# A change to a kernel

A Trainium2 kernel in raw Bass. Each change is traced through the code before it is run; then its result is given, and at the end why.

## The inputs

From the reference program:

~~~python
kernel_name = 'mk_seq_postln_d2_jaxref_r8_2ad373'
~~~

The reference program's inputs, by name, type and shape:

~~~text
L0_attn_x: float32 [1, 1024, 256]
L0_attn_Wq: float32 [16, 256, 16]
L0_attn_bq: float32 [16, 16]
L0_attn_Wk: float32 [16, 256, 16]
L0_attn_bk: float32 [16, 16]
L0_attn_Wv: float32 [16, 256, 16]
L0_attn_bv: float32 [16, 16]
L0_attn_Wo: float32 [256, 256]
L0_attn_bo: float32 [256]
L0_ffn_w_router: float32 [8, 256]
L0_ffn_wg: float32 [8, 128, 256]
L0_ffn_wu: float32 [8, 128, 256]
L0_ffn_wd: float32 [8, 256, 128]
L0_ffn_sw_gate: float32 [512, 256]
L0_ffn_sw_up: float32 [512, 256]
L0_ffn_sw_down: float32 [256, 512]
L0_ffn_gate_w: float32 [1, 256]
L1_attn_wq: float32 [256, 256]
L1_attn_wk: float32 [256, 256]
L1_attn_wv: float32 [256, 256]
L1_attn_wo: float32 [256, 256]
L1_ffn_Wg: float32 [256, 4]
L1_ffn_bg: float32 [4]
L1_ffn_W1: float32 [4, 256, 1024]
L1_ffn_W2: float32 [4, 1024, 256]
~~~

## The kernel

This version passes the check below. Parts that the changes do not touch are left out, as marked.

~~~python
from contextlib import ExitStack
import numpy as np
import concourse.bass as bass
from concourse import mybir
F32 = mybir.dt.float32
F32R = mybir.dt.float32r
BF16 = mybir.dt.bfloat16
ALU = mybir.AluOpType
ACT = mybir.ActivationFunctionType
AX = mybir.AxisListType
P = 128
T = 1024
D = 256
H = 16
HD = D // H
NT = T // P
KD = D // P
HALF = 512
# ... lines 19 to 27 left out
CAP = T // E1
MT1 = H1 // P
C_ID, C_CM, C_CMT, C_T8, C_T4, C_IOTA, C_SLOT, C_TRI, C_END = 0, 128, 256, 384, 448, 464, 720, 722, 850
ROWS = 3 * HD
SIDE = P // 2
# ... lines 33 to 39 stand in the diff
        self.nc, self.numbers = nc, []
    def __call__(self, name):
        sem = self.enter_context(self.nc.semaphore(name))
        self.numbers.append(sem.num)
        return sem
    def clear(self):
# ... lines 46 to 48 left out
        with self.nc.Block() as block:
            @block.sync
            def _(sp):
                for start, end in zip(starts, ends):
                    sp.sem_clear(range(start, end))
def product(pe, out, lhs, rhs, first, last):
    (lh, ll), (rh, rl) = lhs, rhs
    pe.matmul(out, lh, rl, start=first, stop=False, skip_group_check=True)
    pe.matmul(out, ll, rh, start=False, stop=False, skip_group_check=True)
    return pe.matmul(out, lh, rh, start=False, stop=last, skip_group_check=True)
def load_and_split(nc, mem, dram):
    with ExitStack() as ctx:
        sem = lambda name: mem["semaphore"](name)
# ... lines 62 to 65 left out
        x_high, w_high, low_done, preset = sem("x_high"), sem("w_high"), sem("low_done"), sem("preset")
        block = ctx.enter_context(nc.Block())
        @block.sync
        def _(sp):
            for k in range(KD):
                sp.dma_start(x_raw[:, k, :], dram["x_t"][:, k, :]).then_inc(x_in[k], 16)
            for n in range(2):
                sp.dma_start(w_raw[:, 2 * n:2 * n + 2, :], dram["w_attn"][:, 2 * n:2 * n + 2, :]).then_inc(w_in[n], 16)
            sp.dma_start(mem["consts"][:, :], dram["consts"]).then_inc(consts_in, 16)
            sp.dma_start(mem["bias_qk"][:, :], dram["bias_qk"]).then_inc(rest_in, 16)
            sp.dma_start(mem["bias_v"][:, :], dram["bias_v"].broadcast_to([P, D])).then_inc(rest_in, 16)
            sp.dma_start(mem["bias_o"][:, :], dram["bias_o"].broadcast_to([P, D])).then_inc(rest_in, 16)
            sp.dma_start(mem["bias_g"][:, :], dram["bias_g"].broadcast_to([P, E1])).then_inc(rest_in, 16)
            sp.wait_ge(rest_in, 16 * 4)
        @block.scalar
        def _(act):
            for k in range(KD):
                act.wait_ge(x_in[k], 16)
                act.activation(mem["xt_h"][:, k, :], x_raw[:, k, :], ACT.Copy).then_inc(x_high, 1)
            for n in range(2):
                w = slice(2 * n, 2 * n + 2)
                act.wait_ge(w_in[n], 16)
                act.activation(mem["wa_h"][:, w, :], w_raw[:, w, :], ACT.Copy).then_inc(w_high, 1)
        @block.gpsimd
        def _(pool):
            for side in range(2):
                rows = slice(side * SIDE + 32, (side + 1) * SIDE)
                pool.memset(mem["k_stack"][rows, :, :].bitcast(F32), 1.0).then_inc(preset, 1)
                pool.memset(mem["q_stack"][rows, :, :].bitcast(F32), 0.0).then_inc(preset, 1)
# ... lines 95 to 100 stand in the diff
                dve.wait_ge(x_high, k + 1)
                dve.tensor_tensor(mem["xt_l"][:, k, :], x_raw[:, k, :], mem["xt_h"][:, k, :].bitcast(F32),
                                  ALU.subtract).then_inc(low_done, 1)
            for n in range(2):
                w = slice(2 * n, 2 * n + 2)
# ... lines 106 to 112 stand in the diff
    causal, rope = layer == 0, layer == 1
# ... lines 114 to 120 stand in the diff
    def first_query(kt):
        return kt * P if causal else 0
    def query_tile(s):
        return NT - 1 - s % NT
    def keys_end(qt):
        return (qt + 1) * P if causal else T
# ... lines 127 to 130 left out
    with ExitStack() as ctx:
        sem = lambda name: mem["semaphore"](f"{name}_{layer}")
        sb = lambda name, shape, dt=F32: ctx.enter_context(nc.sbuf_tensor(f"{name}_{layer}", shape, dt))
        probs = sb("probs", [P, 4, T])
        part_rows = sb("part_rows", [P, 4, T], F32R)
# ... lines 136 to 146 stand in the diff
        written = [sem(f"written{m}") for m in range(2 * KD)]
        loaded = [sem(f"loaded{j}") for j in range(4)]
        max_loaded = [sem(f"max_loaded{j}") for j in range(4)]
# ... lines 150 to 158 stand in the diff
        def stack(name, h, rows):
            side, slot = h % 4 // 2, h % 2
# ... lines 161 to 166 stand in the diff
                t, m, _ = units[2 * g]
                rows, high, low = slice(m * P, (m + 1) * P), parts[:, g % 2, 0, :].bitcast(F32), parts[:, g % 2, 1, :].bitcast(F32)
                sp.wait_ge(low_ready, 2 * g + 2)
                sp.dma_start(scratch[t][rows, 0, :], high).then_inc(written[g], 16)
                sp.dma_start(scratch[t][rows, 1, :], high if t == "q" else low).then_inc(written[g], 16)
                sp.dma_start(scratch[t][rows, 2, :], low if t == "q" else high).then_inc(written[g], 16)
            def load_stacks(h):
                for name, t in (("q_stack", "q"), ("k_stack", "k")):
                    src = scratch[t][h * HD:(h + 1) * HD, :, :].rearrange("d l t -> (d l) t")
                    sp.dma_start(stack(name, h, slice(0, ROWS)).bitcast(F32), src).then_inc(loaded[h % 4], 16)
            def load_max(h):
                sp.wait_ge(max_ready, h + 1)
                for i in range(4):
                    dst = stack("q_stack", h, slice(TOP, SIDE)).bitcast(F32).rearrange("l (t i c) -> l t i c", i=4, c=32)[:, :, i, :]
                    sp.dma_start(dst, max_rows[32 * i:32 * i + 2 * NT, h % 2, :]).then_inc(max_loaded[h % 4], 16)
            if rope:
                sp.dma_start(tables, dram["rope"]).then_inc(extra_in, 16)
            else:
                sp.dma_start(mem["x"][:, :, :], dram["x_tok"]).then_inc(extra_in, 16)
            write_parts(0)
            write_parts(1)
            sp.wait_ge(written[0], 48)
            sp.wait_ge(written[1], 48)
            for h in range(4):
                load_stacks(h)
            write_parts(2)
            write_parts(3)
            load_max(0)
# ... lines 195 to 231 stand in the diff
                h, qt = s // NT, query_tile(s)
                parts_of = pieces(0, keys_end(qt))
                if n >= len(parts_of):
                    return
                a, b = parts_of[n]
                if n == 0:
                    if s % NT == 0:
                        pe.wait_ge(loaded[h % 4], 32 * (h // 4 + 1))
                    if s >= 2:
                        pe.wait_ge(scores_free, s - 1)
                mm = pe.matmul(scores_bank(s, a, b), stack("q_stack", h, slice(0, TOP))[:, qt * P:(qt + 1) * P],
                               stack("k_stack", h, slice(0, TOP))[:, a:b], start=True, stop=True)
                if n == len(parts_of) - 1:
                    mm.then_inc(scores_ready, 1)
            def transposed_scores(t, n):
                h, kt, at = t // NT, t % NT, st_number(t) + n
# ... lines 248 to 254 left out
                pe.matmul(bank(at % 3, 0, b - a), stack("k_stack", h, slice(0, SIDE))[:, kt * P:(kt + 1) * P],
                          stack("q_stack", h, slice(0, SIDE))[:, a:b], start=True, stop=True).then_inc(st_ready, 1)
            def times_v(t):
                h, kt = t // NT, t % NT
                first = kt if causal else 0
                if kt == 0 and h:
                    pe.wait_ge(sums_out, h)
                pe.wait_ge(exp_done, st_number(t + 1))
                if causal:
                    pe.wait_ge(masked, t + 1)
                for c in range(QUADS):
                    out = bank(7, h % 2 * (T // QUADS) + first * STRIP, (NT - first) * STRIP)
                    cols = probs[:, t % 4, :].rearrange("p (i c x) -> p c i x", c=QUADS, x=STRIP)[:, c, first:, :]
                    mm = pe.matmul(out[c * 2 * HD:(c + 1) * 2 * HD, :], v_ones[:, h, kt, :], cols,
# ... lines 269 to 289 stand in the diff
                    if t + 2 * NT < H * NT:
                        scores(t + 2 * NT, n)
# ... lines 292 to 299 stand in the diff
                g = u // 2
                act.wait_ge(unit_out, u + 1)
                if g >= 2 and n == 0:
# ... lines 303 to 313 stand in the diff
                    act.wait_ge(st_ready, at + 1)
                    act.activation(probs[:, t % 4, a:b], bank(at % 3, 0, b - a), ACT.Exp).then_inc(exp_done, 1)
# ... lines 316 to 322 stand in the diff
            act.wait_ge(written[3], 48)
            for t in range(H * NT):
# ... lines 325 to 331 stand in the diff
                g, n = u // 2, u % 2
                high, low = [parts[:, g % 2, l, n * HALF:(n + 1) * HALF] for l in range(2)]
                pool.wait_ge(high_ready, u + 1)
                pool.tensor_tensor(low, flat[:, u % 2, :], high.bitcast(F32), ALU.subtract).then_inc(low_ready, 1)
# ... lines 336 to 368 stand in the diff
                t, m, n = units[u]
# ... lines 370 to 376 stand in the diff
                    dve.tensor_scalar(dst, src, bias, scale, ALU.add, ALU.mult).then_inc(unit_out, 1)
                else:
                    cols = slice(n * HALF, (n + 1) * HALF)
                    if u == 0:
# ... lines 381 to 387 stand in the diff
                    dve.tensor_tensor(dst, dst, turned[:, u % 2, :], ALU.add).then_inc(unit_out, 1)
# ... lines 389 to 395 stand in the diff
                end = keys_end(qt)
                dve.wait_ge(scores_ready, s + 1)
                if causal:
                    dve.tensor_tensor_reduce(masked_scores[:, s % 2, 0:end], scores_bank(s, 0, end), mem["wide_mask"][:, T - end:T], 1.0, MASKED,
                                             ALU.add, ALU.max, row_max[:, h % 2, qt:qt + 1]).then_inc(scores_free, 1)
                else:
                    dve.tensor_reduce(row_max[:, h % 2, qt:qt + 1], scores_bank(s, 0, end), AX.X, ALU.max).then_inc(scores_free, 1)
            def finish_max(h):
                high, low = mem["max_parts"][:, 0:NT], mem["max_parts"][:, NT:2 * NT]
                dve.wait_ge(scores_free, (h + 1) * NT)
                dve.tensor_scalar(high, row_max[:, h % 2, :], -1.0, None, ALU.mult).then_inc(fin, 1)
                dve.wait_ge(fin, 2 * h + 1)
                dve.scalar_tensor_tensor(out=low, in0=row_max[:, h % 2, :], scalar=-1.0, in1=high.bitcast(F32),
                                         op0=ALU.mult, op1=ALU.subtract).then_inc(fin, 1)
                dve.wait_ge(fin, 2 * h + 2)
# ... lines 411 to 511 stand in the diff
    return borrowed(mem, 0, 2 * CW).rearrange("p (b c) -> p b c", b=2), borrowed(mem, 2 * CW, KD * NR0)
def experts_memory(mem):
    return borrowed(mem, 0, 2 * KD * H1).rearrange("p (b c) -> p b c", b=2), borrowed(mem, 2 * KD * H1, KD * E1)
class NormStage:
    def __init__(self, nc, ctx, mem, name, last=False):
        self.mem, self.last, self.count = mem, last, 0
        sb = lambda n, shape: ctx.enter_context(nc.sbuf_tensor(f"{n}_{name}", shape, F32))
        sem = lambda n: mem["semaphore"](f"{n}_{name}")
# ... lines 520 to 522 left out
        self.normed, self.turned, self.high, self.low = sem("normed"), sem("x_turned"), sem("xt_high"), sem("xt_low")
    def bank(self, n):
        return self.mem["ps"][:, (4 + n) * HALF:(5 + n) * HALF]
    def statistics(self, dve, t):
        self.count = norm_statistics(dve, self.stats, self.mv, self.mem["x"][:, t, :], t, self.step, self.count)
    def scalar(self, act):
        act.wait_ge(self.step, 2 * NT)
        act.activation(self.std[:, :], self.mv[:, :, 1], ACT.Sqrt, bias=self.mem["eps"][:, :]).then_inc(self.std_ready, 1)
        if not self.last:
            for n in range(4):
                k, g = n % 2, n // 2
                act.wait_ge(self.turned, n + 1)
                act.activation(self.mem["xt_h"][:, k, g * HALF:(g + 1) * HALF], self.bank(n), ACT.Copy).then_inc(self.high, 1)
    def tensor(self, pe):
        for n in range(4):
            k, g = n % 2, n // 2
            pe.wait_ge(self.normed, 4 * (g + 1))
            for t in range(4):
                mm = pe.transpose(self.bank(n)[:, t * P:(t + 1) * P], self.mem["x"][:, 4 * g + t, k * P:(k + 1) * P],
                                  self.mem["consts"][:, C_ID:C_ID + P])
            mm.then_inc(self.turned, 1)
    def vector(self, dve):
        x = self.mem["x"]
        dve.wait_ge(self.std_ready, 1)
        dve.reciprocal(self.rstd[:, :], self.std[:, :]).then_inc(self.rstd_ready, 1)
        dve.wait_ge(self.rstd_ready, 1)
        for t in range(NT):
            dve.tensor_scalar(x[:, t, :], x[:, t, :], self.mv[:, t, 0:1], self.rstd[:, t:t + 1],
                              ALU.subtract, ALU.mult).then_inc(self.normed, 1)
        if not self.last:
            for n in range(4):
                k, g = n % 2, n // 2
                dve.wait_ge(self.high, n + 1)
                xh = self.mem["xt_h"][:, k, g * HALF:(g + 1) * HALF]
                dve.tensor_tensor(self.mem["xt_l"][:, k, g * HALF:(g + 1) * HALF], self.bank(n), xh.bitcast(F32),
                                  ALU.subtract).then_inc(self.low, 1)
class Router:
    def __init__(self, nc, ctx, mem, name, columns, turned_bank, out, by_expert):
        self.mem, self.e, self.out, self.by_expert = mem, columns, out, by_expert
        self.rows = [mem["ps"][0:columns, (turned_bank + n) * HALF:(turned_bank + n + 1) * HALF] for n in range(2)]
        sb = lambda n, shape, dt=F32: ctx.enter_context(nc.sbuf_tensor(f"{n}_{name}", shape, dt))
        sem = lambda n: mem["semaphore"](f"{n}_{name}")
        self.high, self.low = sb("r_h", [P, KD * columns], F32R), sb("r_l", [P, KD * columns], F32R)
        self.high_ready, self.low_ready = sem("r_high"), sem("r_low")
        self.product_ready, self.product_out, self.logits_ready = sem("r_product"), sem("r_product_out"), sem("logits_ready")
    def products(self, pe):
        pe.wait_ge(self.low_ready, 1)
        for n in range(2):
            cols = slice(n * HALF, (n + 1) * HALF)
            for k in range(KD):
                r = slice(k * self.e, (k + 1) * self.e)
                mm = product(pe, self.rows[n], (self.high[:, r], self.low[:, r]),
                             (self.mem["xt_h"][:, k, cols], self.mem["xt_l"][:, k, cols]), k == 0, k == KD - 1)
            mm.then_inc(self.product_ready, 1)
    def turn(self, pe):
        for t in range(NT):
            if t % 4 == 0:
                pe.wait_ge(self.product_out, t // 4 + 1)
            mm = pe.transpose(self.out[:, t * self.e:(t + 1) * self.e], self.by_expert[:, t * P:(t + 1) * P],
                              self.mem["consts"][0:self.e, C_ID:C_ID + self.e])
        mm.then_inc(self.logits_ready, 1)
    def vector(self, dve, raw):
        dve.wait_ge(self.high_ready, 1)
        dve.tensor_tensor(self.low[:, :], raw, self.high[:, :].bitcast(F32), ALU.subtract).then_inc(self.low_ready, 1)
# ... lines 587 to 590 left out
class TopTwo:
    def __init__(self, nc, ctx, mem, name, experts, tri):
        self.mem, self.e, self.tri = mem, experts, tri
        sb = lambda n, shape: ctx.enter_context(nc.sbuf_tensor(f"{n}_{name}", shape, F32))
        sem = lambda n: mem["semaphore"](f"{n}_{name}")
# ... lines 596 to 602 left out
    def scalar(self, act):
        act.wait_ge(self.shift_ready, 1)
        act.activation(self.expd[:, :, :], self.shifted[:, :, :], ACT.Exp).then_inc(self.exp_ready, 1)
    def vector(self, dve):
        e, step = self.e, self.step
        flat = lambda a: a[:, :, :].rearrange("p t (e j) -> p t e j", j=e)
# ... lines 609 to 634 left out
def mixture_0(nc, mem, dram):
    ps, x, xt = mem["ps"], mem["x"], (mem["xt_h"], mem["xt_l"])
    with ExitStack() as ctx:
        sem = lambda name: mem["semaphore"](f"{name}_m0")
        sb = lambda name, shape, dt=F32: ctx.enter_context(nc.sbuf_tensor(f"{name}_m0", shape, dt))
        raw, r_raw = chunks_memory(mem)
# ... lines 641 to 656 left out
        norm = NormStage(nc, ctx, mem, "m0")
        block = ctx.enter_context(nc.Block())
        G, U = 0, 2
        def bank(b):
            return ps[:, b * HALF:(b + 1) * HALF]
# ... lines 662 to 664 left out
        def _(sp):
            sp.dma_start(w_next[:, :, :], dram["w_attn"][:, 4:10, :]).then_inc(next_in, 16)
            with sp.Fori(0, CH // 2 - 1) as i:
                for b in range(2):
                    sp.wait_ge(dn_low, i * 2 + (b + 1))
                    sp.dma_start(raw[:, b, :], dram["w_chunks0"][bass.ds(i * 2 + (b + 2), 1), :, :]
                                 .rearrange("c p n -> (c p) n")).then_inc(loaded[b], 16)
        @block.gpsimd
        def _(pool):
            def low(c, b, w, high, done):
                pool.wait_ge(high, c + 1)
                pool.tensor_tensor(w_l[:, b, w], raw[:, b, w], w_h[:, b, w].bitcast(F32), ALU.subtract).then_inc(done, 1)
            low(0, 0, UPW, up_high, up_low)
            with pool.Fori(0, CH // 2 - 1) as i:
                for b in range(2):
                    low(i * 2 + (b + 1), 1 - b, UPW, up_high, up_low)
                    low(i * 2 + b, b, DNW, dn_high, dn_low)
            low(CH - 1, 1, UPW, up_high, up_low)
            low(CH - 2, 0, DNW, dn_high, dn_low)
            low(CH - 1, 1, DNW, dn_high, dn_low)
            pool.wait_ge(next_high, 1)
            pool.tensor_tensor(mem["wa_l"][:, 4:10, :], w_next[:, :, :], mem["wa_h"][:, 4:10, :].bitcast(F32), ALU.subtract
                               ).then_inc(next_low, 1)
# ... lines 688 to 816 left out
def mixture_1(nc, mem, dram):
    ps, x, consts = mem["ps"], mem["x"], mem["consts"]
# ... lines 819 to 821 left out
    with ExitStack() as ctx:
        sem = lambda name: mem["semaphore"](f"{name}_m1")
        sb = lambda name, shape, dt=F32: ctx.enter_context(nc.sbuf_tensor(f"{name}_m1", shape, dt))
        raw, r_raw = experts_memory(mem)
# ... lines 826 to 833 left out
        before = sb("before", [P, NT, T], BF16)
# ... lines 835 to 847 left out
        preset, logits_out = sem("preset"), sem("logits_out")
# ... lines 849 to 857 left out
        back_ready, added, stored = sem("back_ready"), sem("added"), sem("stored")
        router = Router(nc, ctx, mem, "m1", E1, 2, ps[:, 0:NT * E1], score_row[0:E1, :])
        top = TopTwo(nc, ctx, mem, "m1", E1, C_T4)
        norm = NormStage(nc, ctx, mem, "m1", last=True)
        block = ctx.enter_context(nc.Block())
        def bank(b, a=0, n=HALF):
            return ps[:, b * HALF + a:b * HALF + a + n]
        LOGITS, ROW, DOWN, RANKS, XG, SMALL, UP = 0, 0, 1, 2, 4, 5, 6
        NQ = MT1 // 2
        @block.sync
        def _(sp):
            for e in range(1, E1):
                for n, done in ((0, w1_in), (1, w2_in)):
                    sp.wait_ge(w_low, 2 * (e - 1) + n + 1)
                    sp.dma_start(raw[:, n, :], dram["w_experts1"][e, n]).then_inc(done, 16)
            out = dram["out"].rearrange("(t p) d -> p t d", p=P)
            for t in range(0, NT, 2):
                sp.wait_ge(norm.normed, t + 2)
                sp.dma_start(out[:, t:t + 2, :], x[:, t:t + 2, :]).then_inc(stored, 16)
            sp.wait_ge(stored, 16 * (NT // 2))
        @block.gpsimd
        def _(pool):
            for e in range(E1):
                for n in range(2):
                    pool.wait_ge(w_high, 2 * e + n + 1)
                    at = 2 if n else e % 2
                    pool.tensor_tensor(w_l[:, at, :], raw[:, n, :], w_h[:, at, :].bitcast(F32), ALU.subtract
                                       ).then_inc(w_low, 1)
# ... lines 886 to 934 left out
        def _(pe):
# ... lines 936 to 983 left out
            for e in range(E1):
                pe.wait_ge(xgl_ready, e + 1)
                pe.wait_ge(w_low, 2 * e + 1)
                for q in range(NQ):
# ... lines 988 to 990 left out
                    for half in range(2):
                        for k in range(KD):
                            w = slice(k * H1 + (2 * q + half) * P, k * H1 + (2 * q + half + 1) * P)
                            mm = product(pe, bank(UP + q % 2, half * CAP, CAP), (w_h[:, e % 2, w], w_l[:, e % 2, w]),
# ... lines 995 to 1001 left out
                for s in range(ST):
                    for m in range(MT1):
# ... lines 1004 to 1006 left out
                        mm = product(pe, bank(DOWN, s * D, D), (g_h[:, g], g_l[:, g]),
# ... lines 1008 to 1011 left out
            for t in range(NT):
# ... lines 1013 to 1015 left out
                for e in range(E1):
                    for s in range(ST):
                        for y in y_parts:
                            mm = pe.matmul(bank(RANKS + t % 2, 0, D), one_hot_t[:, e, s, t * P:(t + 1) * P], y[:, e, s, :],
# ... lines 1020 to 1023 left out
        def _(dve):
# ... lines 1025 to 1049 left out
            def compare(e, a):
# ... lines 1051 to 1054 left out
                own, mine = slice(a * P, (a + 1) * P), score[:, a, e:e + 1]
# ... lines 1056 to 1098 left out
            for e in range(E1):
# ... lines 1100 to 1112 left out
                dve.tensor_tensor(scaled[:, :, :], bank(DOWN).rearrange("p (s d) -> p s d", s=ST),
                                  p_slot[:, e % 2, :].unsqueeze(2).broadcast_to([P, ST, D]), ALU.mult).then_inc(scaled_ready, 1)
                dve.wait_ge(yh_ready, e + 1)
                dve.tensor_tensor(y_parts[1][:, e, :, :], scaled[:, :, :], y_parts[0][:, e, :, :].bitcast(F32), ALU.subtract
# ... lines 1117 to 1119 left out
            for t in range(NT):
                dve.wait_ge(back_ready, t + 1)
                dve.tensor_tensor(x[:, t, :], bank(RANKS + t % 2, 0, D), x[:, t, :], ALU.add).then_inc(added, 1)
                dve.wait_ge(added, t + 1)
                norm.statistics(dve, t)
            norm.vector(dve)
def program(nc, dram):
# ... lines 1127 to 1132 stand in the diff
            return c.enter_context(nc.sbuf_tensor(name, shape, dt))
        mem = {
            "ps": ctx.enter_context(nc.psum_tensor("ps", [P, 8 * HALF], F32)),
            "x": sb(ctx, "x", [P, NT, D]),
            "xt_h": sb(ctx, "xt_h", [P, KD, T], F32R),
            "xt_l": sb(ctx, "xt_l", [P, KD, T], F32R),
            "y_sums": sb(ctx, "y_sums", [P, 3, KD, T]),
            "consts": sb(ctx, "consts", [P, C_END]),
            "eps": sb(ctx, "eps", [P, 1]),
            "bias_g": sb(ctx, "bias_g", [P, E1]),
        }
        with ExitStack() as heads:
            mem |= {
                "wide_mask": sb(heads, "wide_mask", [P, T]),
                "bias_qk": sb(heads, "bias_qk", [P, 4]),
                "bias_v": sb(heads, "bias_v", [P, D]),
                "bias_o": sb(heads, "bias_o", [P, D]),
                "wa_h": sb(heads, "wa_h", [P, 10, KD * D], F32R),
                "wa_l": sb(heads, "wa_l", [P, 10, KD * D], F32R),
                "q_stack": sb(heads, "q_stack", [P, 2, T], F32R),
                "k_stack": sb(heads, "k_stack", [P, 2, T], F32R),
                "v_ones": sb(heads, "v_ones", [P, H, NT, 2 * HD]),
                "row_max": sb(heads, "row_max", [P, 2, NT]),
                "max_parts": sb(heads, "max_parts", [P, 32], F32R),
            }
# ... lines 1158 to 1170 stand in the diff
    return w.reshape(k // P, P, n).transpose(1, 0, 2).reshape(P, -1)
def shape_constants():
    c = np.zeros((P, C_END), np.float32)
# ... lines 1174 to 1192 left out
def kernel(**inputs):
# ... lines 1194 to 1225 left out
    dram = {k: nc.dram_tensor(f"in_{k}", v.shape, F32, kind="ExternalInput").ap() for k, v in arrays.items()}
    dram["out"] = nc.dram_tensor("out", (T, D), F32, kind="ExternalOutput").ap()
# ... lines 1228 to 1230 left out
~~~

## The check

Each version is built for the chip and then run in the instruction-level simulator with its race detector on. The run must end, and the outputs must be finite and agree with the reference within bounds. A version can fail by a data race, a semaphore race, a deadlock, NaN or inf, wrong values, a read of memory that it has not written, or a refusal by the build. The simulator fills memory that was never written with NaN and refuses most reads of bytes that still belong to an earlier tile.

## Change 1, to the kernel above

~~~diff
--- before.py
+++ after.py
@@ -33,7 +33,7 @@
 TOP = SIDE - 2
 QUADS = P // (2 * HD)
 STRIP = P // QUADS
-WARM = (1, 3)
+GROUPS = ((0, H // 2), (H // 2, H - 2))
 class Semaphores(ExitStack):
     def __init__(self, nc):
         super().__init__()
@@ -95,6 +95,7 @@
         @block.vector
         def _(dve):
             dve.memset(mem["v_ones"][:, :, :, HD:2 * HD], 1.0).then_inc(preset, 1)
+            dve.memset(mem["wide_mask"][:, 0:T - P], 0.0).then_inc(preset, 1)
             dve.memset(mem["eps"][:, :], EPS).then_inc(preset, 1)
             dve.memset(mem["max_parts"][:, :].bitcast(F32), 0.0).then_inc(preset, 1)
             for k in range(KD):
@@ -106,7 +107,6 @@
                 dve.wait_ge(w_high, n + 1)
                 dve.tensor_tensor(mem["wa_l"][:, w, :], w_raw[:, w, :], mem["wa_h"][:, w, :].bitcast(F32),
                                   ALU.subtract).then_inc(low_done, 1)
-            dve.memset(mem["wide_mask"][:, 0:T - P], 0.0).then_inc(preset, 1)
             dve.wait_ge(consts_in, 16)
             dve.tensor_copy(mem["wide_mask"][:, T - P:T], mem["consts"][:, C_CM:C_CMT]).then_inc(low_done, 1)
 def attention(nc, mem, dram, layer):
@@ -114,7 +114,7 @@
     ps = mem["ps"]
     scratch = {"q": dram["q_parts"], "k": dram["k_parts"]}
     units = [(t, m, n) for m in range(KD) for t in "qk" for n in range(2)]
-    unit_bank, unit_after = (0, 2, 4, 6, 0, 2, 6, 0), (0, 0, 0, 0, 1, 2, 4, 5)
+    w_o = 9 if rope else 3
     w_at = {"q": 4, "qp": 5, "k": 6, "kp": 7, "v": 8} if rope else {"q": 0, "k": 1, "v": 2}
     def pieces(a, b):
         return [(c, min(c + HALF, b)) for c in range(a, b, HALF)]
@@ -136,11 +136,15 @@
         halves = lambda n: probs[:, n, :].rearrange("p (u c) -> p u c", u=2)
         flat, turned = halves(0), halves(1)
         parts = part_rows[:, :, :].rearrange("p (g l) t -> p g l t", l=2)
-        masked_scores = part_rows[:, 0:2, :].bitcast(F32)
+        masked_scores = mem["y_sums"][:, 1, :, :]
         tables = probs[:, 2:4, :]
+        yt_h, yt_l = part_rows[:, 0:2, :], part_rows[:, 2:4, :]
+        y_raw, normed, inverse = (mem["y_sums"][:, n, :, :] for n in range(3))
         v_ones, row_max = mem["v_ones"], mem["row_max"]
         max_rows = sb("max_rows", [P, 2, 32])
-        sums = sb("sums", [P, 2, T // QUADS])
+        sums, turned_sums, own = (sb(name, [P, 2, T // QUADS]) for name in ("sums", "turned_sums", "own"))
+        own_h, own_l = (sb(name, [P, 2, T // QUADS], F32R) for name in ("own_h", "own_l"))
+        shared_sums = sb("shared_sums", [P, H // KD * T // P])
         unit_ready, unit_out, high_ready, low_ready = sem("unit_ready"), sem("unit_out"), sem("high_ready"), sem("low_ready")
         rope_step = sem("rope_step")
         v_ready, v_out = sem("v_ready"), sem("v_out")
@@ -150,9 +154,15 @@
         scores_ready, scores_free, fin, max_ready = sem("scores_ready"), sem("scores_free"), sem("fin"), sem("max_ready")
         st_ready, exp_done, masked = sem("st_ready"), sem("exp_done"), sem("masked")
         pv_ready, sums_out, sums_written = sem("pv_ready"), sem("sums_out"), sem("sums_written")
-        stored = [sem("sums_stored0"), sem("sums_stored1")]
-        extra_in, recip_ready = sem("extra_in"), sem("sums_inverted")
-        biased = sem("x_biased")
+        stored = [sem("y_stored0"), sem("y_stored1")]
+        group_in, group_done = [sem("group0_in"), sem("group1_in")], sem("group_done")
+        group_out, inverse_in = [sem("group0_out"), sem("group1_out")], [sem("inverse0_in"), sem("inverse1_in")]
+        group_normed, group_high, group_low = sem("group_normed"), sem("group_high"), sem("group_low")
+        own_step, own_stored = sem("own_step"), sem("own_stored")
+        extra_in, biased = sem("extra_in"), sem("x_biased")
+        o_ready, o_out = sem("o_ready"), sem("o_out")
+        norm = NormStage(nc, ctx, mem, f"a{layer}")
+        mem["first_in"] = [sem("first0_in"), sem("first1_in"), sem("router_in")]
         block = ctx.enter_context(nc.Block())
         def bank(b, a=0, n=HALF):
             return ps[:, b * HALF + a:b * HALF + a + n]
@@ -161,6 +171,20 @@
             return mem[name][side * SIDE + rows.start:side * SIDE + rows.stop, slot, :]
         def scores_bank(s, a, b):
             return ps[:, (3 + 2 * (s % 2)) * HALF + a:(3 + 2 * (s % 2)) * HALF + b]
+        def store_heads(queue, h, transfers, signal, count):
+            rows = slice(h % 8 * HD, (h % 8 + 1) * HD)
+            for i in transfers:
+                c, (dst, src) = i % QUADS, ((yt_h, own_h), (yt_l, own_l))[i // QUADS]
+                queue.wait_ge(signal, count + i // QUADS)
+                queue.dma_start(by_tokens(dst[rows, 1, :].bitcast(F32))[:, c, :, :],
+                                src[c * 2 * HD:c * 2 * HD + HD, h % 2, :].bitcast(F32).rearrange("p (i x) -> p i x", x=STRIP)
+                                ).then_inc(own_stored, 16)
+        def out_bank(t):
+            return bank(3 + t // 2, t % 2 * D, D)
+        def by_strips(a):
+            return a.rearrange("p (c i x) -> p c i x", c=QUADS, x=STRIP)
+        def by_tokens(a):
+            return a.rearrange("p (i c x) -> p c i x", c=QUADS, x=STRIP)
         @block.sync
         def _(sp):
             def write_parts(g):
@@ -195,37 +219,67 @@
             load_max(1)
             sp.wait_ge(written[2], 48)
             sp.wait_ge(written[3], 48)
+            def group_flat(g):
+                heads = slice(GROUPS[g][0], GROUPS[g][1])
+                return dram["sum_rows"][heads].rearrange("h t -> (h t)").rearrange("(p x) -> p x", x=64)
+            def read_group(g):
+                sp.wait_ge(sums_written, 32 * GROUPS[g][1])
+                sp.dma_start(shared_sums[0:T * (GROUPS[g][1] - GROUPS[g][0]) // 64, :], group_flat(g)).then_inc(group_in[g], 16)
+            def write_group(g):
+                sp.wait_ge(group_done, g + 1)
+                sp.dma_start(group_flat(g), shared_sums[0:T * (GROUPS[g][1] - GROUPS[g][0]) // 64, :]).then_inc(group_out[g], 16)
+            def spread_group(g):
+                sp.wait_ge(group_out[g], 16)
+                for h in range(*GROUPS[g]):
+                    rows = slice(h % 8 * HD, (h % 8 + 1) * HD)
+                    sp.dma_start(inverse[rows, g, :], dram["sum_rows"][h:h + 1].broadcast_to([HD, T])).then_inc(inverse_in[g], 16)
             for h in range(H):
                 if h + 4 < H:
                     sp.wait_ge(st_ready, st_number((h + 1) * NT))
                     load_stacks(h + 4)
                 if h + 2 < H:
                     load_max(h + 2)
+                if h == 9:
+                    read_group(0)
+                if h == 11:
+                    write_group(0)
+                if h == 12:
+                    spread_group(0)
+            read_group(1)
+            write_group(1)
+            spread_group(1)
+            store_heads(sp, H - 2, range(2 * QUADS), own_step, 4)
+            store_heads(sp, H - 1, range(QUADS), own_step, 9)
             sp.wait_ge(extra_in, 16)
-            for k in range(KD):
-                sp.wait_ge(stored[k], 32 * H // KD)
+            sp.wait_ge(group_low, 2)
+            raw, r_raw = (chunks_memory if layer == 0 else experts_memory)(mem)
+            for n in range(2):
+                first = dram["w_chunks0"][n] if layer == 0 else dram["w_experts1"][0, n]
+                sp.dma_start(raw[:, n, :], first).then_inc(mem["first_in"][n], 16)
+                if n == 0:
+                    sp.dma_start(r_raw, dram[f"w_router{layer}"]).then_inc(mem["first_in"][2], 16)
         @block.tensor
         def _(pe):
             def unit(u):
                 t, m, n = units[u]
-                if unit_after[u]:
-                    pe.wait_ge(unit_out, unit_after[u])
+                if u >= 4:
+                    pe.wait_ge(unit_out, u - 3)
                 cols = slice(n * HALF, (n + 1) * HALF)
                 for r, name in enumerate([t, t + "p"][:1 + rope]):
                     for k in range(KD):
                         w = slice(k * D + m * P, k * D + (m + 1) * P)
-                        mm = product(pe, bank(unit_bank[u] + r),
+                        mm = product(pe, bank(2 * (u % 4) + r),
                                      (mem["wa_h"][:, w_at[name], w], mem["wa_l"][:, w_at[name], w]),
                                      (mem["xt_h"][:, k, cols], mem["xt_l"][:, k, cols]), k == 0, k == KD - 1)
                 mm.then_inc(unit_ready, 1)
             def project_v(t):
-                if t == 0:
-                    pe.wait_ge(unit_out, 3)
-                if t >= 2:
+                if t < 2:
+                    pe.wait_ge(unit_out, 5)
+                else:
                     pe.wait_ge(v_out, t - 1)
                 for k in range(KD):
                     toks, w = slice(t * P, (t + 1) * P), slice(k * D, (k + 1) * D)
-                    mm = product(pe, bank(4 + t % 2, 0, D), (mem["xt_h"][:, k, toks], mem["xt_l"][:, k, toks]),
+                    mm = product(pe, bank(t % 2, 0, D), (mem["xt_h"][:, k, toks], mem["xt_l"][:, k, toks]),
                                  (mem["wa_h"][:, w_at["v"], w], mem["wa_l"][:, w_at["v"], w]), k == 0, k == KD - 1)
                 mm.then_inc(v_ready, 1)
             def scores(s, n):
@@ -269,21 +323,20 @@
                                    start=kt == 0, stop=True, skip_group_check=True)
                 if kt == NT - 1:
                     mm.then_inc(pv_ready, 1)
-            def keep_warm():
-                pe.matmul(bank(7), mem["wa_h"][:, 0, 0:P], mem["xt_h"][:, 0, 0:HALF], start=True, stop=True)
-            for u in range(4):
+            def keep_warm(b, n):
+                pe.matmul(bank(b, 0, n), mem["wa_h"][:, 0, 0:P], mem["xt_h"][:, 0, 0:n], start=True, stop=True)
+            for u in range(8):
                 unit(u)
-            for t in range(NT):
-                project_v(t)
-            for u in range(4, 8):
-                unit(u)
-            pe.wait_ge(v_out, NT)
+            if not rope:
+                for t in range(NT):
+                    project_v(t)
             pe.wait_ge(unit_out, 8)
             for s in range(2 * NT):
                 scores(s, 0)
                 scores(s, 1)
-                for _ in range(WARM[layer]):
-                    keep_warm()
+                if rope and s % 2:
+                    project_v(s // 2)
+            pe.wait_ge(v_out, NT)
             for t in range(H * NT):
                 for n in range(2):
                     transposed_scores(t, n)
@@ -292,8 +345,27 @@
                 if t >= 3 and t % 2:
                     times_v(t - 3)
                     times_v(t - 2)
+                if causal and t + 2 * NT == H * NT:
+                    pe.wait_ge(scores_free, H * NT)
+                if causal and t + 2 * NT >= H * NT:
+                    keep_warm(3, D)
             times_v(H * NT - 2)
             times_v(H * NT - 1)
+            def project_out(t, k):
+                toks, w = slice(t * P, (t + 1) * P), slice(k * D, (k + 1) * D)
+                return product(pe, out_bank(t), (yt_h[:, k, toks], yt_l[:, k, toks]),
+                               (mem["wa_h"][:, w_o, w], mem["wa_l"][:, w_o, w]), k == 0 and t % 2 == 0, k == KD - 1)
+            pe.wait_ge(group_low, 1)
+            pe.wait_ge(scores_free, H * NT)
+            for t in range(NT):
+                project_out(t, 0)
+            for _ in range(6):
+                keep_warm(0, HALF)
+            pe.wait_ge(group_low, 2)
+            pe.wait_ge(own_stored, 2 * 16 * 2 * QUADS)
+            for t in range(NT):
+                project_out(t, 1).then_inc(o_ready, 1)
+            norm.tensor(pe)
         @block.scalar
         def _(act):
             for u, (t, m, n) in enumerate(units):
@@ -303,11 +375,11 @@
                     act.wait_ge(written[g - 2], 48)
                 act.activation(parts[:, g % 2, 0, n * HALF:(n + 1) * HALF], flat[:, u % 2, :], ACT.Copy
                                ).then_inc(high_ready, 1)
-                if rope and u == 3:
-                    for tile in range(NT):
-                        act.wait_ge(v_ready, tile + 1)
-                        act.activation(v_ones[:, :, tile, 0:HD], bank(4 + tile % 2, 0, D).rearrange("p (h d) -> p h d", d=HD),
-                                       ACT.Copy).then_inc(v_out, 1)
+            if rope:
+                for tile in range(NT):
+                    act.wait_ge(v_ready, tile + 1)
+                    act.activation(v_ones[:, :, tile, 0:HD], bank(tile % 2, 0, D).rearrange("p (h d) -> p h d", d=HD),
+                                   ACT.Copy).then_inc(v_out, 1)
             def exps(t):
                 for n, (a, b) in enumerate(st_pieces(t)):
                     at = st_number(t) + n
@@ -316,7 +388,7 @@
             def take_sums(h):
                 act.wait_ge(pv_ready, h + 1)
                 if h >= 2:
-                    act.wait_ge(sums_written, 16 * (h - 1))
+                    act.wait_ge(sums_written, 32 * (h - 1))
                 act.activation(sums[:, h % 2, :], bank(7, h % 2 * (T // QUADS), T // QUADS), ACT.Copy).then_inc(sums_out, 1)
             act.wait_ge(low_ready, 8)
             act.wait_ge(written[2], 48)
@@ -325,7 +397,8 @@
                 exps(t)
                 if t % NT == 1 and t > NT:
                     take_sums(t // NT - 1)
-            take_sums(H - 1)
+            store_heads(act, H - 1, range(QUADS, 2 * QUADS), own_step, 9)
+            norm.scalar(act)
         @block.gpsimd
         def _(pool):
             def unit_low(u):
@@ -336,33 +409,32 @@
             def write_sums(h):
                 pool.wait_ge(sums_out, h + 1)
                 pool.dma_start(dram["head_sums"][h], sums[:, h % 2, :]).then_inc(sums_written, 16)
+                pool.dma_start(dram["sum_rows"][h].rearrange("(c x) -> c x", c=QUADS), sums[HD:P:2 * HD, h % 2, :]
+                               ).then_inc(sums_written, 16)
             def load_sums(h):
-                pool.wait_ge(sums_written, 16 * (h + 1))
+                pool.wait_ge(sums_written, 32 * (h + 1))
                 src = dram["head_sums"][h].rearrange("(c n d) x -> n d c x", c=QUADS, d=HD)
-                for n in range(2):
-                    dst = mem["y_sums"][h % 8 * HD:(h % 8 + 1) * HD, 2 * n, h // 8, :].rearrange("p (c x) -> p c x", c=QUADS)
-                    pool.dma_start(dst, src[n]).then_inc(stored[h // 8], 16)
-            for u in range(4):
-                unit_low(u)
-            for u in range(4, 8):
-                pool.wait_ge(written[u // 2 - 2], 48)
-                unit_low(u)
+                dst = y_raw[h % 8 * HD:(h % 8 + 1) * HD, h // 8, :].rearrange("p (c x) -> p c x", c=QUADS)
+                pool.dma_start(dst, src[0]).then_inc(stored[h // 8], 16)
+            if rope:
+                for u in range(8):
+                    if u >= 4:
+                        pool.wait_ge(written[u // 2 - 2], 48)
+                    unit_low(u)
+            else:
+                pool.wait_ge(extra_in, 16)
+                for t in range(NT):
+                    pool.tensor_tensor(mem["x"][:, t, :], mem["x"][:, t, :], mem["bias_o"][:, :], ALU.add).then_inc(biased, 1)
             for t in range(H * NT):
                 h, kt = t // NT, t % NT
                 if causal:
                     pool.wait_ge(exp_done, st_number(t) + 1)
                     block_of = probs[:, t % 4, kt * P:(kt + 1) * P]
                     pool.affine_select(block_of, block_of, [[1, P]], ALU.is_ge, 0.0, base=0, channel_multiplier=-1).then_inc(masked, 1)
-                if h and kt == 3:
+                if h and kt == 3 and h < H - 1:
                     write_sums(h - 1)
-                if h and kt == 6:
+                if h and kt == 6 and h < H - 1:
                     load_sums(h - 1)
-            write_sums(H - 1)
-            load_sums(H - 1)
-            if layer == 0:
-                pool.wait_ge(extra_in, 16)
-                for t in range(NT):
-                    pool.tensor_tensor(mem["x"][:, t, :], mem["x"][:, t, :], mem["bias_o"][:, :], ALU.add).then_inc(biased, 1)
         @block.vector
         def _(dve):
             def unit_to_flat(u):
@@ -370,7 +442,7 @@
                 dve.wait_ge(unit_ready, u + 1)
                 if u >= 2:
                     dve.wait_ge(low_ready, u - 1)
-                src, dst = bank(unit_bank[u]), flat[:, u % 2, :]
+                src, dst = bank(2 * (u % 4)), flat[:, u % 2, :]
                 scale = HD ** -0.5 if t == "q" else 1.0
                 if not rope:
                     bias = mem["bias_qk"][:, 2 * (t == "k") + m:2 * (t == "k") + m + 1]
@@ -381,7 +453,7 @@
                         dve.wait_ge(extra_in, 16)
                     dve.scalar_tensor_tensor(out=dst, in0=src, scalar=scale, in1=tables[:, 0, cols],
                                              op0=ALU.mult, op1=ALU.mult).then_inc(rope_step, 1)
-                    dve.scalar_tensor_tensor(out=turned[:, u % 2, :], in0=bank(unit_bank[u] + 1), scalar=scale,
+                    dve.scalar_tensor_tensor(out=turned[:, u % 2, :], in0=bank(2 * (u % 4) + 1), scalar=scale,
                                              in1=tables[:, 1, cols], op0=ALU.mult, op1=ALU.mult
                                              ).then_inc(rope_step, 1)
                     dve.wait_ge(rope_step, 2 * u + 2)
@@ -389,7 +461,7 @@
             def v_to_sbuf(t):
                 dve.wait_ge(v_ready, t + 1)
                 heads = lambda a: a.rearrange("p (h d) -> p h d", d=HD)
-                dve.tensor_tensor(v_ones[:, :, t, 0:HD], heads(bank(4 + t % 2, 0, D)), heads(mem["bias_v"][:, :]), ALU.add
+                dve.tensor_tensor(v_ones[:, :, t, 0:HD], heads(bank(t % 2, 0, D)), heads(mem["bias_v"][:, :]), ALU.add
                                   ).then_inc(v_out, 1)
             def tile_max(s):
                 h, qt = s // NT, query_tile(s)
@@ -411,101 +483,73 @@
                 if h >= 2:
                     dve.wait_ge(max_loaded[(h - 2) % 4], 64 * ((h - 2) // 4 + 1))
                 dve.transpose(max_rows[:, h % 2, :], mem["max_parts"][:, :].bitcast(F32)).then_inc(max_ready, 1)
-            for u in range(4):
+            def unit_low(u):
+                g, n = u // 2, u % 2
+                high, low = [parts[:, g % 2, l, n * HALF:(n + 1) * HALF] for l in range(2)]
+                dve.wait_ge(high_ready, u + 1)
+                if g >= 2:
+                    dve.wait_ge(written[g - 2], 48)
+                dve.tensor_tensor(low, flat[:, u % 2, :], high.bitcast(F32), ALU.subtract).then_inc(low_ready, 1)
+            for u in range(8):
                 unit_to_flat(u)
+                if not rope and u:
+                    unit_low(u - 1)
             if not rope:
+                unit_low(7)
                 for t in range(NT):
                     v_to_sbuf(t)
-            for u in range(4, 8):
-                unit_to_flat(u)
-            if causal:
-                dve.wait_ge(written[2], 48)
-                dve.wait_ge(written[3], 48)
+            def invert_group(g):
+                rows = slice(0, T * (GROUPS[g][1] - GROUPS[g][0]) // 64)
+                dve.wait_ge(group_in[g], 16)
+                dve.reciprocal(shared_sums[rows, :], shared_sums[rows, :]).then_inc(group_done, 1)
             for h in range(H):
                 for s in range(h * NT, (h + 1) * NT):
                     tile_max(s)
                 finish_max(h)
-            dve.wait_ge(stored[0], 32 * H // KD)
-            dve.reciprocal(mem["y_sums"][:, 2, 0, :], mem["y_sums"][:, 2, 0, :]).then_inc(recip_ready, 1)
+                if h == 12:
+                    invert_group(0)
+            def group(g, rows):
+                dve.wait_ge(stored[g], 16 * (rows.stop // HD))
+                dve.wait_ge(inverse_in[g], 16 * (rows.stop // HD))
+                dve.tensor_tensor(by_tokens(normed[rows, g, :]), by_strips(y_raw[rows, g, :]), by_strips(inverse[rows, g, :]), ALU.mult
+                                  ).then_inc(group_normed, 1)
+                dve.wait_ge(group_normed, g + 1)
+                dve.tensor_copy(yt_h[rows, g, :], normed[rows, g, :]).then_inc(group_high, 1)
+                dve.wait_ge(group_high, g + 1)
+                dve.tensor_tensor(yt_l[rows, g, :], normed[rows, g, :], yt_h[rows, g, :].bitcast(F32), ALU.subtract
+                                  ).then_inc(group_low, 1)
+            def own_head(h, src):
+                n, count = h % 2, 5 * (h - (H - 2))
+                dve.stream_shuffle(turned_sums[:, n, :], src, [HD + i % HD for i in range(2 * HD)]).then_inc(own_step, 1)
+                dve.wait_ge(own_step, count + 1)
+                dve.reciprocal(turned_sums[:, n, :], turned_sums[:, n, :]).then_inc(own_step, 1)
+                dve.wait_ge(own_step, count + 2)
+                dve.tensor_tensor(own[:, n, :], src, turned_sums[:, n, :], ALU.mult).then_inc(own_step, 1)
+                dve.wait_ge(own_step, count + 3)
+                dve.tensor_copy(own_h[:, n, :], own[:, n, :]).then_inc(own_step, 1)
+                dve.wait_ge(own_step, count + 4)
+                dve.tensor_tensor(own_l[:, n, :], own[:, n, :], own_h[:, n, :].bitcast(F32), ALU.subtract).then_inc(own_step, 1)
+            group(0, slice(0, P))
+            invert_group(1)
+            dve.wait_ge(sums_out, H - 1)
+            own_head(H - 2, sums[:, (H - 2) % 2, :])
+            group(1, slice(0, P - 2 * HD))
+            dve.wait_ge(pv_ready, H)
+            own_head(H - 1, bank(7, (H - 1) % 2 * (T // QUADS), T // QUADS))
+            dve.wait_ge(extra_in, 16)
+            if not rope:
+                dve.wait_ge(biased, NT)
+            for t in range(NT):
+                dve.wait_ge(o_ready, t + 1)
+                dve.tensor_tensor(mem["x"][:, t, :], out_bank(t), mem["x"][:, t, :], ALU.add).then_inc(o_out, 1)
+                dve.wait_ge(o_out, t + 1)
+                norm.statistics(dve, t)
+            norm.vector(dve)
 def norm_statistics(dve, stats, mv, rows, t, step, count):
     dve.bn_stats(stats[:, t % 2, :], rows).then_inc(step, 1)
     dve.wait_ge(step, count + 1)
     dve.bn_aggr(mv[:, t, :], stats[:, t % 2, :]).then_inc(step, 1)
     return count + 2
-def output_projection(nc, mem, dram, layer):
-    ps, x = mem["ps"], mem["x"]
-    y_sums, exp_sums = mem["y_sums"][:, 0, :, :], mem["y_sums"][:, 2, :, :]
-    w_o = 3 if layer == 0 else 9
-    with ExitStack() as ctx:
-        sem = lambda name: mem["semaphore"](f"{name}_{layer}")
-        sb = lambda name, shape, dt=F32: ctx.enter_context(nc.sbuf_tensor(f"{name}_{layer}", shape, dt))
-        yt_h, yt_l = sb("yt_h", [P, KD, T], F32R), sb("yt_l", [P, KD, T], F32R)
-        recip_ready = sem("recip_ready")
-        y_ready, high_ready, low_ready = sem("y_ready"), sem("y_high"), sem("y_low")
-        normed = mem["y_sums"][:, 1, :, :]
-        o_ready, o_out = sem("o_ready"), sem("o_out")
-        norm = NormStage(nc, ctx, mem, f"a{layer}")
-        mem["first_in"] = [sem("first0_in"), sem("first1_in"), sem("router_in")]
-        block = ctx.enter_context(nc.Block())
-        @block.sync
-        def _(sp):
-            sp.wait_ge(low_ready, 4)
-            raw, r_raw = (chunks_memory if layer == 0 else experts_memory)(mem)
-            for n in range(2):
-                first = dram["w_chunks0"][n] if layer == 0 else dram["w_experts1"][0, n]
-                sp.dma_start(raw[:, n, :], first).then_inc(mem["first_in"][n], 16)
-                if n == 0:
-                    sp.dma_start(r_raw, dram[f"w_router{layer}"]).then_inc(mem["first_in"][2], 16)
-        def quarter(a, n):
-            k, g = n % 2, n // 2
-            return a[:, k, g * HALF:(g + 1) * HALF]
-        def strips(a, n):
-            k, g = n % 2, n // 2
-            return a[:, k, :].rearrange("p (c i x) -> p c i x", c=QUADS, x=STRIP)[:, :, 4 * g:4 * g + 4, :]
-        def in_strips(a, n):
-            return quarter(a, n).rearrange("p (i c x) -> p c i x", c=QUADS, x=STRIP)
-        def out_bank(t):
-            return ps[:, (2 + t % 2) * HALF:(2 + t % 2) * HALF + D]
-        @block.tensor
-        def _(pe):
-            for t in range(NT):
-                if t % 4 == 0:
-                    pe.wait_ge(low_ready, 2 + 2 * (t // 4))
-                if t >= 2:
-                    pe.wait_ge(o_out, t - 1)
-                toks = slice(t * P, (t + 1) * P)
-                for k in range(KD):
-                    w = slice(k * D, (k + 1) * D)
-                    mm = product(pe, out_bank(t), (yt_h[:, k, toks], yt_l[:, k, toks]),
-                                 (mem["wa_h"][:, w_o, w], mem["wa_l"][:, w_o, w]), k == 0, k == KD - 1)
-                mm.then_inc(o_ready, 1)
-            norm.tensor(pe)
-        @block.scalar
-        def _(act):
-            for n in range(4):
-                act.wait_ge(y_ready, n + 1)
-                act.activation(quarter(yt_h, n), quarter(normed, n), ACT.Copy).then_inc(high_ready, 1)
-            norm.scalar(act)
-        @block.gpsimd
-        def _(pool):
-            for n in range(4):
-                pool.wait_ge(high_ready, n + 1)
-                pool.tensor_tensor(quarter(yt_l, n), quarter(normed, n), quarter(yt_h, n).bitcast(F32), ALU.subtract
-                                   ).then_inc(low_ready, 1)
-        @block.vector
-        def _(dve):
-            for g in range(2):
-                dve.reciprocal(strips(exp_sums, 2 * g + 1), strips(exp_sums, 2 * g + 1)).then_inc(recip_ready, 1)
-                for n in (2 * g, 2 * g + 1):
-                    if n % 2:
-                        dve.wait_ge(recip_ready, g + 1)
-                    dve.tensor_tensor(in_strips(normed, n), strips(y_sums, n), strips(exp_sums, n), ALU.mult).then_inc(y_ready, 1)
-            for t in range(NT):
-                dve.wait_ge(o_ready, t + 1)
-                dve.tensor_tensor(x[:, t, :], out_bank(t), x[:, t, :], ALU.add).then_inc(o_out, 1)
-                dve.wait_ge(o_out, t + 1)
-                norm.statistics(dve, t)
-            norm.vector(dve)
 def borrowed(mem, start, width):
     return mem["y_sums"][:, :, :, :].rearrange("p n k t -> p (n k t)")[:, start:start + width]
 def chunks_memory(mem):
@@ -1127,6 +1171,7 @@
     dram = dict(dram)
     for t in "qk":
         dram[f"{t}_parts"] = nc.dram_tensor(f"{t}_parts", (D, 3, T), F32, kind="Internal").ap()
+    dram["sum_rows"] = nc.dram_tensor("sum_rows", (H, T), F32, kind="Internal").ap()
     dram["head_sums"] = nc.dram_tensor("head_sums", (H, P, T // QUADS), F32, kind="Internal").ap()
     with ExitStack() as ctx:
         def sb(c, name, shape, dt=F32):
@@ -1158,13 +1203,11 @@
             with Semaphores(nc) as mem["semaphore"]:
                 load_and_split(nc, mem, dram)
                 attention(nc, mem, dram, 0)
-                output_projection(nc, mem, dram, 0)
                 mixture_0(nc, mem, dram)
                 mem["semaphore"].clear()
             last = ctx.enter_context(Semaphores(nc))
             mem["semaphore"] = last
             attention(nc, mem, dram, 1)
-            output_projection(nc, mem, dram, 1)
         mixture_1(nc, mem, dram)
 def contraction_first(w):
     k, n = w.shape
~~~

### Trace

1. Hunks in order.
- `WARM` becomes `GROUPS = ((0, 8), (8, 14))`.
- The `wide_mask` memset moves up on DVE.
- `unit_bank` goes; `w_o` arrives.
- New views: `masked_scores` and `normed` on `y_sums[:, 1]`, `y_raw` on slab 0, `inverse` on slab 2, `yt_h`/`yt_l` on `part_rows`. New tiles `turned_sums`, `own`, `own_h`, `own_l`, `shared_sums`. New semaphores.
- Helpers `store_heads`, `out_bank` (banks 3 to 6), `by_strips`, `by_tokens`.
- SP: read, write and spread of groups, own-head stores, first weight loads.
- PE: units in banks `2 * (u % 4) + r`, V in banks 0/1, new order, `keep_warm`, `project_out`, `norm.tensor`.
- ACT: V copies move; `sums_written` counts 32 per head; `take_sums(H - 1)` goes.
- Pool: second DMA in `write_sums`, one DMA in `load_sums`, bias add moves first.
- DVE: `unit_low`, `invert_group`, `group`, `own_head`, residual add, norm.
- `output_projection` is removed; DRAM `sum_rows` (16, 1024) is added.

2. Constants: QUADS = 128/32 = 4, STRIP = 32, T // QUADS = 256. `shared_sums` is [128, 16 // 2 * 1024 // 128] = [128, 64]. Group 0 needs 1024·8/64 = 128 rows, group 1 needs 96. Both fit. The moved memset touches only `wide_mask[:, 0:896]`, apart from its neighbours. The space total cannot be formed, since the mixture tiles are left out.

3. Unit banks. Unit u writes banks 2(u%4) and +1; u = 4 waits `unit_out >= 1`, u = 7 waits 4, which is DVE's read of unit u-4. In the rope case `unit_out` follows `rope_step`, so both banks are read. V tiles 0 and 1 use banks 0/1, last used by unit 4, and wait `unit_out, 5`. Scores use banks 3 to 6 after `pe.wait_ge(unit_out, 8)`. `transposed_scores` reuses banks 0 to 2 after `pe.wait_ge(v_out, NT)`. These reuses are ordered.

4. Layer 0 split on DVE. Order: flat 0, flat 1, low 0, flat 2, low 1. `unit_to_flat(2)` waits `low_ready >= 1`, raised by low 0 earlier on the queue. `unit_low(4)` waits `written[0] >= 48`; SP's `write_parts(0)` needs `low_ready >= 2`, already given. `unit_low(6)` needs `written[1]`, which needs 4. No cycle. The removed `written[2]`/`written[3]` waits guarded `part_rows`, which `masked_scores` no longer uses.

5. Layer 1 start. ACT finishes eight units (needing `written[0]`, `written[1]`, fed by Pool), then copies V. PE issues `project_v(s // 2)` at odd s, tiles 0 to 7, and tile t ≥ 2 waits `v_out >= t - 1`. Scores need `loaded`, which needs only `written[0..1]`. This runs through.

6. `sums_written` now receives two DMAs per head. Can `>= 32(h+1)` be met by head h+1's increments? Pool's order is write(0) at t = 11, load(0) at t = 14 with `pool.wait_ge(sums_written, 32)`, write(1) at t = 19. The next pair is issued only after the full count is seen. So 32k is reached only with heads below k complete. ACT waits 32(h-1), SP waits 256 and 448; all are such boundaries. `h < H - 1` gives heads 0 to 13, total 448. ACT takes heads 0 to 14, so `sums_out` ends at 15, matching `dve.wait_ge(sums_out, H - 1)` and PE's wait at h = 15. `stored[0]` reaches 8·16 = 128 and `stored[1]` 6·16 = 96; `group` waits 16·8 and 16·6. `inverse_in` has the same totals.

7. Group 0 and deadlock. SP at h = 9 has issued `load_max(11)` and waits 256; write(7) needs `take_sums(7)` at t = 65, which needs no maxima past head 9's. At h = 11 SP issues `load_stacks(15)` and `load_max(13)`, the latter waiting `max_ready >= 14`. DVE runs `invert_group(0)` after `finish_max(12)`, needing `group_in[0]`, issued at h = 9. Then `finish_max(13)` needs scores of head 13, whose stacks were loaded at h = 9, and `max_loaded` of head 11. No cycle appears.

8. `shared_sums` reuse. `read_group(1)` overwrites rows 0 to 95; `write_group(0)` read them, and `spread_group(0)` waited `group_out[0] >= 16` before on SP. `sum_rows` accesses chain through `group_in`, `group_done`, `group_out`. Rows 14 and 15 are never read. The source `sums[16:128:32]` steps partitions in dim 0 and gives [4, 256] against `(c x) -> c x`; rows 16, 48, 80, 112 are the ones columns' sums. Whether the builder accepts a stepped partition dim on a DMA, the Trainium skill does not say.

9. `normed` against `masked_scores`. The last masked write is tile 127; `finish_max(15)` waits `scores_free >= 128` before `group(0)`. `yt_h` overwrites `part_rows`, last read by `write_parts` (g = 2, 3). DVE itself no longer waits on `written[2..3]`, but SP waits on them before `read_group(0)` and `spread_group(0)`, and `group(0)` waits `inverse_in[0]`. The order is carried through. `group(1)` covers partitions 0 to 95; the stores fill 96 to 127.

10. `own_head`. The mask `HD + i % HD` over 32 entries brings the sum rows to every row of a quadrant; rows 0 to 15 become y/sum. Steps: head 14 counts 1 to 5, head 15 counts 6 to 10. SP waits 4 for high and 5 for low; for head 15 SP waits 9 (high), ACT waits 9 + 1 = 10 (low). `own_stored` totals 16·16 = 256 = `2 * 16 * 2 * QUADS`. Source [16, 8, 32] matches `by_tokens(...)[:, c]`. Head 15 reads bank 7 after `pv_ready >= 16`, all PE writes done; ACT's read of head 14 in that bank ended at `sums_out >= 15`. Each DVE op has at most one PSUM input. On `stream_shuffle` from PSUM, the Trainium skill page "VectorE: DVE Perf Modes" lists a 1× rate for PSUM operands.

11. `project_out`. Even t with k = 0 has `start=True` and clears the bank's bits; odd t writes columns 256 to 511 with clear bits, overwrites, then adds. This is the idiom in the Trainium skill page "PSUM — Partial Sum Buffer": first flag once per bank, disjoint columns. `keep_warm(3, D)` comes after `scores_free >= 128` and before that clear. `keep_warm(0, HALF)` follows `times_v(127)`, which waited `exp_done` for all pieces.

12. Reading the output banks. Tiles 0 and 1 share bank 3: `bank(3 + t // 2, t % 2 * D, D)`. PE issues `project_out(t, 1).then_inc(o_ready, 1)` for t = 0 to 7 with no wait between them. DVE waits `o_ready >= 1` and reads `out_bank(0)`, columns 0 to 255 of bank 3, all partitions. PE's next three matmuls write columns 256 to 511 of bank 3. Does anything hold DVE until tile 1 is done? `dve.wait_ge(o_ready, t + 1)` is the only wait; PE waits on no `o_out`. The same holds for t = 2, 4, 6 in banks 4, 5, 6. The removed stage alternated banks 2 and 3 with an `o_out` wait. The same PSUM page states that a PE write and a DVE read in one bank and quadrant collide even on disjoint columns. DVE is free at that moment, since `own_stored` follows its last `own_step`, and `biased` and `extra_in` were met long before.

13. Remaining. `norm.tensor` writes banks 4 and 5 after `normed >= 4`, which follows all eight adds through `std_ready`. SP's weight loads into `y_sums` wait `group_low >= 2`, after the last read of all three slabs. The bias add waits `extra_in` and DVE waits `biased >= 8`.

14. Weighing. Counts, deadlock checks and accumulation flags close. The build questions of steps 8 and 10 show no broken rule. The bank 3 pair in step 12 is unordered on every schedule and is met at the end of layer 0's attention. The forecast is a PSUM bank conflict, reported as a data race, unless the detector tracks only bytes.

Verdict before the run: it fails with a data race (chance of passing: 30 in 100).

### Result

The version failed with a data race.

~~~text
PsumBankConflict: PSUM bank conflict (core 0): DVE READ(ps) and the earlier PE WRITE(ps) both use PSUM bank 3, partitions 0-31, and nothing orders them: the earlier instruction is PE instruction #1044 and engine DVE is only synchronized with PE instructions through #1041.
Prior Instruction I-1992 :  PE Matmult out=[dt.float32@ps_set+1792:[[4096, 128], [1, 256]]] in=[dt.float32r@wa_h_set+1792:[[5120, 128], [1, 256]], dt.float32r@part_rows_0_set+1152:[[4096, 128], [1, 128]]] start_tensor_calc=False stop_tensor_calc=True tile_size=(128, 128) tile_position=(0, 0)  update:S[o_ready_0]++1
Current Instruction I-3303 : DVE TensorTensor wait:S[o_ready_0]>=1 out=[dt.float32@x_set:[[2048, 128], [1, 256]]] in=[dt.float32@ps_set+1536:[[4096, 128], [1, 256]], dt.float32@x_set:[[2048, 128], [1, 256]]] op=AluOpType.add  update:S[o_out_0]++1
~~~

## Trying a fix

Step 12 found this: I-1992, PE #1044, writes columns 256 to 511 of bank 3 (`ps_set+1792`) for tile 1, while DVE's I-3303 reads `out_bank(0)` at `ps_set+1536` after `o_ready_0` >= 1, which covers PE only through #1041. Each DVE read must wait for its bank's second tile.

~~~diff
--- before.py
+++ after.py
@@ -541,5 +541,5 @@
                 dve.wait_ge(biased, NT)
             for t in range(NT):
-                dve.wait_ge(o_ready, t + 1)
+                dve.wait_ge(o_ready, t // 2 * 2 + 2)
                 dve.tensor_tensor(mem["x"][:, t, :], out_bank(t), mem["x"][:, t, :], ALU.add).then_inc(o_out, 1)
                 dve.wait_ge(o_out, t + 1)
~~~

The waits become 2, 2, 4, 4, 6, 6, 8, 8, so both tiles of banks 3 to 6 are written before DVE reads either. The largest count equals the eight `o_ready` increments, and PE raises them without waiting on `o_out`, so no cycle forms. Later PE writes there follow `normed`, after all adds. No space is added. The remaining risk is a fault that the stop hid, in the norm, the later stages or layer 1. Chance of passing: 86 in 100.

The patched version passed the check.

The run confirms that waiting for both tiles of a bank before either DVE read clears the conflict in the simulator, and that none of the later faults the forecast feared shows in the check; the patched version was not run on a chip. The patch cures the fault. It gives up the overlap of an even tile's residual add with the odd tile's matmuls in that bank, and keeps the rest of the change.

## Why change 1 failed

The rule, from the message and from the Trainium skill page "PSUM — Partial Sum Buffer": two engines may not touch one bank and quadrant unordered, even on disjoint columns. That page reports a `PSUM_COLLISION` error and wrong reads on trn2, so on a chip the run can end with that error and wrong sums when the two overlap. Before the change each tile had its bank to itself until `pe.wait_ge(o_out, t - 1)` freed it, so a count of one tile was enough.

The trace in hindsight. Step 12 decided it, with the right bank, columns and wait. The doubt in step 14, a detector that tracks only bytes, is settled: it checks by bank and partitions. The patched version keeps the stepped-partition DMA of step 8 and the `stream_shuffle` from PSUM of step 10, so the build and simulator accept both. Steps 7 and 11 leaned on `st_number` and `st_pieces`, whose lines are left out.

To carry over. When a change packs two matmul outputs into one PSUM bank, check that every PE write to the quadrants of that bank that the reader touches is ordered before or after the read, not only the writes to the reader's own columns. Either the reader waits for the write, as in the patch, or PE waits for the read.
